# A change to a kernel

A Trainium2 kernel in raw Bass. Each change is traced through the code before it is run; then its result is given, and at the end why.

## The inputs

From the reference program:

~~~python
kernel_name = 'mk_prb_d2_jaxref_r4_bc7f5e'
~~~

The reference program's inputs, by name, type and shape:

~~~text
L0_attn_x: float32 [16, 512, 256]
L0_attn_Wq: float32 [256, 1024]
L0_attn_Wk: float32 [256, 256]
L0_attn_Wv: float32 [256, 256]
L0_attn_Wo: float32 [1024, 256]
L0_attn_polarity_direction: float32 [16]
L0_attn_gtp_gamma: float32 [16]
L0_ffn_g1: float32 [256]
L0_ffn_w_qkv: float32 [256, 768]
L0_ffn_w_o: float32 [256, 256]
L0_ffn_g2: float32 [256]
L0_ffn_w_router: float32 [256, 8]
L0_ffn_w1: float32 [8, 256, 512]
L0_ffn_w2: float32 [8, 512, 256]
L1_attn_w_qkv: float32 [768, 256]
L1_attn_w_out: float32 [256, 256]
L1_attn_b_out: float32 [256]
L1_ffn_W_r: float32 [256, 256]
L1_ffn_W_k: float32 [256, 256]
L1_ffn_W_v: float32 [256, 256]
L1_ffn_mu_r: float32 [256]
L1_ffn_mu_k: float32 [256]
~~~

## The kernel

This version passes the check below. Parts that the changes do not touch are left out, as marked.

~~~python
from contextlib import ExitStack
import concourse.bass as bass
from concourse import mybir
F32 = mybir.dt.float32
BF16 = mybir.dt.bfloat16
F16 = mybir.dt.float16
I32 = mybir.dt.int32
U32 = mybir.dt.uint32
ALU = mybir.AluOpType
ACT = mybir.ActivationFunctionType
AX = mybir.AxisListType
P = 128
B, T, D = 16, 512, 256
NT = T // P
NC = D // P
HS, DS = 16, 16
HQ, HKV, DH = 16, 4, 64
E, FFN, CAP = 8, 512, 320
NEG = -1.0e9
ROOT = 8.0
LN_EPS, RMS_EPS = 1e-5, 1e-6
MASK = -1.0e30
QUERY = "hhhmml"
KEY = "hmlhmh"
class Room:
    pass
# ... lines 27 to 33 stand in the diff
            return ctx.enter_context(nc.sbuf_tensor("moe_" + name, shape, dt))
        numbers = []
        def sem(name):
            v = ctx.enter_context(nc.semaphore("moe_" + name))
            numbers.append(v.num)
# ... lines 39 to 47 stand in the diff
        rank = sb("rank", [P, T], F32)
        zero = sb("zero", [P, T], F32)
        slot = sb("slot", [P, T], F32)
# ... lines 51 to 306 stand in the diff
        self.filled = [0] * len(banks)
        self.total = 0
        self.at, self.order = {}, {}
    def take(self, key, k):
        self.at[key] = (k, self.filled[k])
        self.filled[k] += 1
        return self.banks[k], self.free[k], self.filled[k] - 1
    def full(self, key, last):
        self.total += 1
        self.order[key] = self.total
        last.then_inc(self.ready, 1)
# ... lines 318 to 324 left out
def layer0(nc, a, x1_d, xf_d, gt_d, bias_d, K):
    ctx = ExitStack()
    with ctx:
        def sb(name, shape, dt):
            return ctx.enter_context(nc.sbuf_tensor("l0_" + name, shape, dt))
        def ps(name, shape, dt):
            return ctx.enter_context(nc.psum_tensor("l0_" + name, shape, dt))
        numbers = []
        def sem(name):
            v = ctx.enter_context(nc.semaphore("l0_" + name))
            numbers.append(v.num)
            return v
# ... lines 337 to 339 left out
        FIRST, LAST = -FRAME, B * FRAME + 64
# ... lines 341 to 343 left out
        ident, ident_b, minus_half = K.ident, K.ident_b, K.minus_half
        bank = [ps(f"bank{i}", [P, 512], F32) for i in range(8)]
        S, MAXT, TB, OT = bank[0:2], bank[2], bank[4:6], bank[6]
# ... lines 347 to 353 left out
        w_r = sb("w_r", [P, NC, E], F32)
# ... lines 355 to 399 left out
        s.loaded, s.setup, s.setup_a, s.pol_loaded, s.bias_kept = (sem(n) for n in ("loaded", "setup", "setup_a", "pol_loaded", "bias_kept"))
        s.scores_ready, s.max_ready, s.split, s.max_turned, s.max_placed, s.t_ready, s.exp_ready, s.pv_ready, s.out_copied = (
            sem(n) for n in ("scores_ready", "max_ready", "split", "max_turned", "max_placed", "t_ready", "exp_ready", "pv_ready", "out_copied"))
# ... lines 403 to 415 left out
        s.exp8, s.link, s.router, s.gt_stored, s.x1_stored = (sem(n) for n in ("exp8", "link", "router", "gt_stored", "x1_stored"))
        lo, hi = K.sem_range(numbers)
# ... lines 418 to 423 left out
        with nc.Block() as block:
# ... lines 425 to 449 left out
            def _(pool):
# ... lines 451 to 459 left out
                nc.gpsimd.affine_select(out=ones_of[:, :], in_=ones_of[:, :], compare_op=ALU.is_ge, fill=0.0, base=-96, pattern=[[-3, H]],
                                        channel_multiplier=1).then_inc(s.setup, 1)
# ... lines 462 to 465 left out
                nc.gpsimd.affine_select(out=ones_of[:, :], in_=ones_of[:, :], compare_op=ALU.is_ge, fill=0.0, base=98, pattern=[[3, H]],
                                        channel_multiplier=-1).then_inc(s.setup, 1)
# ... lines 468 to 472 left out
            def _(dve):
                ramp, ramp_pos, decay, causal01 = (arena[:, k, :] for k in range(4))
                dve.wait_ge(s.setup, 12)
                dve.wait_ge(s.pol_loaded, 32)
                nc.vector.tensor_scalar(ramp_pos, ramp, 0.0, None, ALU.max)
                nc.vector.tensor_scalar(causal01, ramp, 0.0, None, ALU.is_ge)
                nc.vector.tensor_scalar(gamma[:, :], gamma[:, :], 1e-4, -1.0, ALU.max, ALU.mult)
                nc.vector.tensor_scalar(pol[:, :], pol[:, :], -1.0, 1.0, ALU.max, ALU.min).then_inc(s.setup, 1)
                dve.wait_ge(s.setup, 13)
                nc.vector.tensor_scalar(pol[:, :], pol[:, :], -ROOT / T, None, ALU.mult).then_inc(s.setup, 1)
                dve.wait_ge(s.setup, BIAS_FROM)
                n = BIAS_FROM
                for h in range(HQ):
                    dve.wait_ge(s.setup_a, h + 1)
                    nc.vector.tensor_tensor(decay, decay, causal01, ALU.mult).then_inc(s.setup, 1)
                    dve.wait_ge(s.setup, n + 1)
                    nc.vector.tensor_scalar(decay, decay, -1.0, -NEG * ROOT, ALU.add, ALU.mult).then_inc(s.setup, 1)
                    dve.wait_ge(s.setup, n + 2)
                    if h > 3:
                        dve.wait_ge(s.bias_kept, 16 * (h // 2 - 1))
                    nc.vector.scalar_tensor_tensor(bias[:, h // 2 % 2, h % 2, :], ramp_pos, pol[:, h:h + 1], decay, ALU.mult, ALU.add).then_inc(s.setup, 1)
                    n += 3
            @block.scalar
            def _(act):
                for h in range(HQ):
                    act.wait_ge(s.setup, BIAS_FROM + 3 * h)
                    nc.scalar.activation(arena[:, 2, :], arena[:, 1, :], ACT.Exp, scale=gamma[:, h:h + 1]).then_inc(s.setup_a, 1)
        nc.all_engine_barrier(sems_to_clear=range(lo, hi))
        with nc.Block() as block:
            @block.tensor
            def _(pe):
# ... lines 504 to 568 left out
                def values_g(b, g, k):
# ... lines 570 to 578 left out
                    last = 2 * k + 1
# ... lines 580 to 585 left out
                def fill_proj0(b, m, e, d, k):
# ... lines 587 to 593 left out
                    ins = nc.tensor.matmul(W.bank(key)[:, :], w0[:, d, (2 * m + e) * P:(2 * m + e + 1) * P], xnT[:, d, :], start=d == 0, stop=d == NC - 1)
                    if d == NC - 1:
                        W.full(key, ins)
                def fill_v0(b, t, k):
# ... lines 598 to 601 left out
                    for d in range(NC):
                        ins = nc.tensor.matmul(W.bank(key)[:, (t % 2) * D:(t % 2 + 1) * D], xnT[:, d, t * P:(t + 1) * P], w0[:, d, 1280:1536],
# ... lines 604 to 606 left out
                def fill_wo(b, t, part, k):
# ... lines 608 to 613 left out
                    for g in (2 * part, 2 * part + 1):
                        ins = nc.tensor.matmul(W.bank(key)[:, (t % 2) * D:(t % 2 + 1) * D], outT[:, g, t * P:(t + 1) * P], wo0[:, g, :], start=g == 0, stop=g == 7)
                    if t % 2 and part == 3:
                        W.full(key, ins)
                def fill_xrT(c, half, k):
# ... lines 619 to 621 left out
                    for t in range(NT):
                        ins = nc.tensor.transpose(to[:, t * P:(t + 1) * P], xr[:, t, half * P:(half + 1) * P], ident[:, :])
                    W.full(("xrT", c, half), ins)
                def fill_xnT(c, half, k):
# ... lines 626 to 628 left out
                    for t in range(NT):
                        ins = nc.tensor.transpose(to[:, t * P:(t + 1) * P], xn[c % 2][:, t, half * P:(half + 1) * P], ident[:, :])
                    W.full(("xnT", c, half), ins)
                def fill_qk(c, j, d, k):
# ... lines 633 to 639 left out
                    ins = nc.tensor.matmul(W.bank(key)[:, :], w_qkv[:, d, j * P:(j + 1) * P], projT[:, d, :], start=d == 0, stop=d == NC - 1)
# ... lines 641 to 809 left out
                def link(ins):
                    ins.then_inc(s.link, 1)
                    steps[0] += 1
                    dve.wait_ge(s.link, steps[0])
# ... lines 814 to 1370 left out
        nc.all_engine_barrier(sems_to_clear=range(lo, hi))
def layer1(nc, a, x1_d, out_d, K):
    ctx = ExitStack()
    with ctx:
        def sb(name, shape, dt):
            return ctx.enter_context(nc.sbuf_tensor("l1_" + name, shape, dt))
        def ps(name, shape, dt):
            return ctx.enter_context(nc.psum_tensor("l1_" + name, shape, dt))
        numbers = []
        def sem(name):
            v = ctx.enter_context(nc.semaphore("l1_" + name))
            numbers.append(v.num)
            return v
# ... lines 1384 to 1388 left out
        ident, ident_b, minus_half = K.ident, K.ident_b, K.minus_half
        bank = [ps(f"bank{i}", [P, 512], F32) for i in range(8)]
        S, TB, OT, MAXT = bank[0:2], bank[2:4], bank[4], bank[5]
# ... lines 1392 to 1412 left out
        gate = sb("gate", [P, NT, D], F32)
# ... lines 1414 to 1420 left out
        turned = [[sb(f"turned{s_}{k}", [P, T], F32) for k in range(4)] for s_ in range(2)]
# ... lines 1422 to 1428 left out
        s.loaded, s.setup = sem("loaded"), sem("setup")
# ... lines 1430 to 1436 left out
        s.stored = [sem("stored0"), sem("stored1")]
        lo, hi = K.sem_range(numbers)
# ... lines 1439 to 1448 left out
            def _(sp):
                sp.wait_ge(s.setup, 1)
                v = a["w_out"].rearrange("(g i d) n -> i d g n", g=4, i=4)
                for i in range(4):
                    sp.dma_start(w_o[32 * i:32 * i + DS, :, :], v[i]).then_inc(s.loaded, 16)
                sp.dma_start(w_qkv[:, :, :], a["w_qkv1"].rearrange("(c p) n -> p c n", p=P)).then_inc(s.loaded, 16)
                for k, n in enumerate(("W_r", "W_k", "W_v")):
                    sp.dma_start(w_rkv[:, k, :, :], a[n].rearrange("(c p) n -> p c n", p=P)).then_inc(s.loaded, 16)
                sp.dma_start(cos[:, :], a["cos_1"]).then_inc(s.loaded, 16)
                sp.dma_start(sin[:, :], a["sin_1"]).then_inc(s.loaded, 16)
                sp.dma_start(mu[:, 0, :], a["mu_r"].rearrange("(c p) -> p c", p=P), allow_slow_non_contiguous=True).then_inc(s.loaded, 16)
                sp.dma_start(mu[:, 1, :], a["mu_k"].rearrange("(c p) -> p c", p=P), allow_slow_non_contiguous=True).then_inc(s.loaded, 16)
                sp.dma_start(b_out[:, :], a["b_out"].partition_broadcast(P)).then_inc(s.loaded, 16)
                sp.wait_ge(s.loaded, 16 * 13)
            @block.gpsimd
            def _(pool):
                nc.gpsimd.memset(w_o[:, :, :], 0.0).then_inc(s.setup, 1)
                nc.gpsimd.memset(ones_of[:, :], 1.0).then_inc(s.setup, 1)
                pool.wait_ge(s.setup, 2)
                nc.gpsimd.affine_select(out=ones_of[:, :], in_=ones_of[:, :], compare_op=ALU.is_ge, fill=0.0, base=-96, pattern=[[-3, H]],
                                        channel_multiplier=1).then_inc(s.setup, 1)
                pool.wait_ge(s.setup, 3)
                nc.gpsimd.affine_select(out=ones_of[:, :], in_=ones_of[:, :], compare_op=ALU.is_ge, fill=0.0, base=98, pattern=[[3, H]],
                                        channel_multiplier=-1).then_inc(s.setup, 1)
                pool.wait_ge(s.setup, 4)
                for k in range(2):
                    for g in range(HS // H):
                        nc.gpsimd.tensor_copy(ks[k][96:128, g * H:(g + 1) * H, :], ones_of[96:128, :].unsqueeze(2).to_broadcast([32, H, T])).then_inc(s.setup, 1)
                pool.wait_ge(s.setup, 12)
                for k in range(2):
                    nc.gpsimd.memset(vpad[k][:, :, :, :], 1.0)
                nc.gpsimd.memset(max_parts[:, :, :], 0.0)
                nc.gpsimd.memset(xnT[:, :, 0:1], 0.0)
            @block.vector
            def _(dve):
                dve.wait_ge(s.loaded, 16 * 13)
                nc.vector.tensor_scalar(one_mu[:, :, :], mu[:, :, :], -1.0, 1.0, ALU.mult, ALU.add)
        nc.all_engine_barrier(sems_to_clear=range(lo, hi))
        with nc.Block() as block:
# ... lines 1488 to 1867 left out
            def _(pool):
                def split(q):
# ... lines 1870 to 1872 left out
                    rest = max_rest[:, q % 2, :]
# ... lines 1874 to 1889 left out
                def rest(c, a2):
# ... lines 1891 to 1894 left out
                def low(c, a2):
                    w = turned[a2]
                    for e in range(2):
                        pool.wait_ge(s.mid_done, 4 * c + 2 * a2 + e + 1)
                        nc.gpsimd.tensor_tensor(parts[2 * a2 + e][:, 2, :], w[2 + e][:, :], parts[2 * a2 + e][:, 1, :], ALU.subtract).then_inc(s.low_done, 1)
                def widen(b, g):
                    pool.wait_ge(*W.emptied(("sums", b, g)))
                    nc.gpsimd.tensor_copy(wide[:, g % 2, :].rearrange("p (u d) -> p u d", d=32),
                                          recip[:, g % 2, :].unsqueeze(2).to_broadcast([P, NT * H, 32])).then_inc(s.widened, 1)
                def square(c, k):
                    pool.wait_ge(*W.emptied(("key", c, k)))
                    nc.gpsimd.tensor_tensor(prevT[:, 1, k, :], prevT[:, 0, k, :], prevT[:, 0, k, :], ALU.mult).then_inc(s.key_done, 1)
                def sigmoid(c, half):
                    g = gate[:, 2 * half:2 * half + 2, :]
                    pool.wait_ge(*W.emptied(("rec", c, half)))
                    nc.gpsimd.tensor_scalar(g, g, 0.5, 0.5, ALU.mult, ALU.add).then_inc(s.gate_done, 1)
                def sum_up(c, half):
                    to = total[c % 2][:, 2 * half:2 * half + 2, :]
                    pool.wait_ge(*W.emptied(("val", c, half)))
                    if c > 1:
                        pool.wait_ge(s.stored[c % 2], 16 * (c // 2))
                    nc.gpsimd.tensor_tensor(to, gate[:, 2 * half:2 * half + 2, :], x[c % 2][:, 2 * half:2 * half + 2, :], ALU.add).then_inc(s.summed, 1)
                def add_bias(c, half):
                    to = total[c % 2][:, 2 * half:2 * half + 2, :]
                    pool.wait_ge(s.summed, 2 * c + half + 1)
                    nc.gpsimd.tensor_tensor(to, to, b_out[:, :].unsqueeze(1).to_broadcast([P, 2, D]), ALU.add).then_inc(s.total_ready, 1)
                for n in range(FIRST, LAST):
# ... lines 1922 to 1933 left out
                    if there(c):
                        if r == 8:
                            rotate(c, 0)
                        if r == 13:
                            rest(c, 0)
# ... lines 1939 to 1942 left out
                        if r == 23:
                            rest(c, 1)
# ... lines 1945 to 1957 left out
            @block.sync
            def _(sp):
                def load_x(c):
                    wait(sp, s.summed, 2 * (c - 1))
                    sp.dma_start(x[c % 2][:, :, :], x1_d[c * T:(c + 1) * T, :].rearrange("(t p) d -> p t d", p=P)).then_inc(s.x_loaded[c % 2], 16)
                def stack(c, part, side):
                    done = (s.high_done, s.mid_done, s.low_done)[part]
                    to, order = ((qs, QUERY), (ks, KEY))[side]
                    for e in range(2):
                        sp.wait_ge(done, 4 * c + 2 * side + e + 1)
                        for slot in range(6):
                            if order[slot] == "hml"[part]:
                                row = DS * slot + DS // 2 * e
                                sp.dma_start(to[c % 2][row:row + DS // 2, :, :], parts[2 * side + e][:, part, :]).then_inc(s.stacked[c % 2], 16)
                def store(b):
                    for half in range(2):
                        sp.wait_ge(*W.emptied(("out", b, half)))
                    sp.dma_start(out_d[b:b + 1].rearrange("b (t p) d -> p (b t) d", p=P), total[b % 2][:, :, :]).then_inc(s.stored[b % 2], 16)
                load_x(0)
                for f in range(-1, B + 1):
# ... lines 1978 to 1982 left out
                        for side in range(2):
                            for part in range(3):
                                stack(c, part, side)
                    if there(f - 1):
                        store(f - 1)
                sp.wait_ge(s.stored[0], 16 * (B // 2))
                sp.wait_ge(s.stored[1], 16 * (B // 2))
def two_layers(nc, a, out_d):
# ... lines 1991 to 1996 stand in the diff
        ident = ctx.enter_context(nc.sbuf_tensor("ident", [P, P], F32))
# ... lines 1998 to 2008 stand in the diff
            def _(pool):
                nc.gpsimd.memset(minus_half[:, :], -0.5)
                nc.gpsimd.memset(ident[:, :], 0.0).then_inc(made, 1)
                pool.wait_ge(made, 1)
                nc.gpsimd.affine_select(out=ident[:, :], in_=ident[:, :], compare_op=ALU.not_equal, fill=1.0, base=0,
                                        pattern=[[-1, P]], channel_multiplier=1).then_inc(made, 1)
                pool.wait_ge(made, 2)
                nc.gpsimd.tensor_copy(ident_b[:, :], ident[:, :]).then_inc(made, 1)
            @block.sync
# ... lines 2018 to 2028 stand in the diff
    f = np.float32
    pos = np.arange(T, dtype=f)
    def angles(freq):
        return (pos[:, None] * freq[None, :].astype(f)).astype(f)
    half0 = DH // 2
    tables = {}
    for n, freq in (("0", f(1.0) / np.power(f(10000.0), np.arange(half0, dtype=f) / f(half0))),
                    ("c", np.power(f(10000.0), f(-2.0) * (np.arange(DS // 2, dtype=f) / f(DS)))),
                    ("1", f(1.0) / np.power(f(10000.0), np.arange(0, DS, 2, dtype=f) / f(DS)))):
        ang = angles(freq).T
        ang = np.tile(np.repeat(ang, 2, axis=0), (2, 1)) if n == "0" else np.repeat(ang, HS, axis=0)
        tables["cos_" + n] = np.ascontiguousarray(np.cos(ang).astype(f))
        tables["sin_" + n] = np.ascontiguousarray(np.sin(ang).astype(f))
    return tables
# ... lines 2043 to 2058 left out
def tokens_by_row(x):
    import numpy as np
    return np.ascontiguousarray(x.reshape(B, NT, P, D).transpose(0, 2, 1, 3))
# ... lines 2062 to 2064 left out
def kernel(**inputs):
# ... lines 2066 to 2071 left out
    arrays = {
# ... lines 2073 to 2075 left out
        "w1": lay("L0_ffn_w1"), "w2": lay("L0_ffn_w2"), "w_qkv1": pairs_apart(lay("L1_attn_w_qkv", True), False), "w_out": lay("L1_attn_w_out", True),
# ... lines 2077 to 2081 left out
    a = {n: nc.dram_tensor("in_" + n, v.shape, F32, kind="ExternalInput").ap() for n, v in arrays.items()}
# ... lines 2083 to 2086 left out
~~~

## The check

Each version is built for the chip and then run in the instruction-level simulator with its race detector on. The run must end, and the outputs must be finite and agree with the reference within bounds. A version can fail by a data race, a semaphore race, a deadlock, NaN or inf, wrong values, a read of memory that it has not written, or a refusal by the build. The simulator fills memory that was never written with NaN and refuses most reads of bytes that still belong to an earlier tile.

## Change 1, to the kernel above

~~~diff
--- before.py
+++ after.py
@@ -27,7 +27,7 @@
 def wait(eng, sem, n):
     if n > 0:
         eng.wait_ge(sem, n)
-def experts(nc, a, x1_d, xf_d, gt_d, K):
+def experts(nc, a, x1_d, xf_d, gt_d, list_d, K):
     ctx = ExitStack()
     with ctx:
         def sb(name, shape, dt):
@@ -39,9 +39,13 @@
             return v
         bank = [ctx.enter_context(nc.psum_tensor(f"moe_bank{i}", [P, 512], F32)) for i in range(8)]
         ident = K.ident
-        PICKS = 16
         C = B
-        BITS = 30
+        COLS = NT * C
+        ROUNDS, TOP_BIT = 15, 28
+        LOW = 16
+        HIGH = CAP // LOW
+        sizes = [P, P, CAP - 2 * P]
+        AHEAD = 2
         gates = sb("gates", [P, T], F32)
         hit = sb("hit", [P, T], F32)
         equal = sb("equal", [P, T], F32)
@@ -51,256 +55,265 @@
         same = sb("same", [P, P], F32)
         before = sb("before", [P, P], F32)
         found = sb("found", [P, 1], I32)
-        trial = sb("trial", [P, 1], I32)
-        bit_f = sb("bit_f", [P, 1], F32)
-        bit_i = sb("bit_i", [P, 1], I32)
+        trial = sb("trial", [P, 3], I32)
+        bits_f = sb("bits_f", [P, ROUNDS, 3], F32)
+        bits_i = sb("bits_i", [P, ROUNDS, 3], I32)
         kept = sb("kept", [P, 1], I32)
-        count = sb("count", [P, 1], F32)
+        passed = sb("passed", [P, 3], F32)
+        reached = sb("reached", [P, 1], F32)
+        count = sb("count", [P, 3], F32)
         left = sb("left", [P, 1], F32)
-        slotT = sb("slotT", [P, NT, P], F32)
+        slot_i = sb("slot_i", [P, NT, P], I32)
+        low_i = sb("low_i", [P, NT, P], I32)
+        slot_low = sb("slot_low", [P, NT, P], F32)
+        slot_high = sb("slot_high", [P, NT, P], F32)
         gateT = sb("gateT", [P, NT, P], F32)
-        rest = sb("rest", [P, NT, P], F32)
-        facts = sb("facts", [P, NT, P, 6], BF16)
-        slot_e = sb("slot_e", [P, NT, C], F32)
-        facts_e = sb("facts_e", [P, NT, C, 6], BF16)
-        iota_slot = sb("iota_slot", [P, CAP], F16)
+        token = sb("token", [P, NT, C], F32)
+        lows = sb("lows", [P, LOW], F32)
+        highs = sb("highs", [P, HIGH], F32)
+        is_high = sb("is_high", [P, 2, NT, C, HIGH], F32)
+        is_low = sb("is_low", [P, NT, C, LOW], F32)
+        record = sb("record", [P, 2, NT, C, LOW, 2], F32)
+        table = sb("table", [P, 2, LOW * 2], F32)
+        chosen = sb("chosen", [P, E, 3, 2], F32)
         spare = sb("spare", [P, 3], F32)
-        pick = sb("pick", [P, PICKS, CAP], BF16)
-        got = sb("got", [P, 3, 6], F32)
-        tok = sb("tok", [P, 3], F32)
-        gate_next = sb("gate_next", [P, 3], F32)
-        rows_next = sb("rows_next", [P, 2, 3], F32)
-        gate = sb("gate", [P, 3], F32)
-        unused = sb("unused", [P, 3], F32)
-        idx_in = sb("idx_in", [P, 3], U32)
-        idx_out = sb("idx_out", [P, 3], U32)
-        w1 = sb("w1", [P, NC, FFN], F32)
-        w2 = sb("w2", [P, FFN // P, D], F32)
-        xe = sb("xe", [P, 3, D], F32)
+        absent = sb("absent", [P, 3], F32)
+        idx_in = sb("idx_in", [P, E, 3], U32)
+        idx_out = sb("idx_out", [P, E, 3], U32)
+        w1 = sb("w1", [P, E, NC, FFN], F32)
+        w2 = sb("w2", [P, E, FFN // P, D], F32)
+        xe = sb("xe", [P, 2, 3, D], F32)
         xeT = sb("xeT", [P, NC, CAP], F32)
         hT = sb("hT", [P, FFN // P, CAP], F32)
-        ye = sb("ye", [P, 3, D], F32)
-        sizes = [P, P, CAP - 2 * P]
-        loaded, stored, pool_step, dve_step = sem("loaded"), sem("stored"), sem("pool_step"), sem("dve_step")
-        counted, totals, turned, spread = sem("counted"), sem("totals"), sem("turned"), sem("spread")
-        searched, picked, used, idx_ready = (sem(n) for n in ("searched", "picked", "used", "idx_ready"))
+        ye = sb("ye", [P, 2, 3, D], F32)
+        loaded, cleared, setup, step = sem("loaded"), sem("cleared"), sem("setup"), sem("step")
+        counted, totals, turned, asked = sem("counted"), sem("totals"), sem("turned"), sem("asked")
+        tables_ready, picked, table_copied = sem("tables_ready"), sem("picked"), sem("table_copied")
+        list_out = [sem(f"list_out{e}") for e in range(E)]
+        list_in = [sem(f"list_in{e}") for e in range(E)]
+        weights = [sem(f"weights{e}") for e in range(E)]
+        idx_ready = sem("idx_ready")
+        gathered = [sem("gathered0"), sem("gathered1")]
+        added = [sem(f"added{e}") for e in range(E)]
         xeT_ready, xeT_copied, h_ready, h_done, y_ready, y_done = (
             sem(n) for n in ("xeT_ready", "xeT_copied", "h_ready", "h_done", "y_ready", "y_done"))
-        weights = sem("weights")
         lo, hi = K.sem_range(numbers)
-        gathered, added = K.gathered, K.added
+        FT = FFN // P
+        def h_bank(f):
+            return bank[4 + f % 3]
+        def y_bank(st):
+            return bank[5 + st]
         with nc.Block() as block:
             @block.sync
             def _(sp):
                 sp.dma_start(gates[:, :], gt_d.rearrange("e (c q) -> (e c) q", c=C)).then_inc(loaded, 16)
-                sp.wait_ge(pool_step, 1)
+                sp.wait_ge(setup, 1)
                 for st in range(3):
-                    sp.dma_start(x1_d[B * T + st * P:B * T + st * P + sizes[st], :], zero[0:sizes[st], 0:D]).then_inc(stored, 16)
-                sp.wait_ge(stored, 48)
+                    sp.dma_start(x1_d[B * T + st * P:B * T + st * P + sizes[st], :], zero[0:sizes[st], 0:D]).then_inc(cleared, 16)
+                for e in range(E):
+                    sp.dma_start(w1[:, e, :, :], a["w1"][e].rearrange("(c p) f -> p c f", p=P)).then_inc(weights[e], 16)
+                    sp.dma_start(w2[:, e, :, :], a["w2"][e].rearrange("(c p) f -> p c f", p=P)).then_inc(weights[e], 16)
+                for e in range(E):
+                    sp.wait_ge(table_copied, e + 1)
+                    sp.dma_start(list_d[e].rearrange("(h l) n -> h (l n)", l=LOW), table[0:HIGH, e % 2, :]).then_inc(list_out[e], 16)
+                    sp.wait_ge(list_out[e], 16)
+                    sp.dma_start(chosen[:, e, 0:2, :], list_d[e, 0:2 * P].rearrange("(s p) n -> p s n", p=P)).then_inc(list_in[e], 16)
+                    sp.dma_start(chosen[0:sizes[2], e, 2, :], list_d[e, 2 * P:CAP]).then_inc(list_in[e], 16)
+                for e in range(E):
+                    sp.wait_ge(weights[e], 32)
+                    sp.wait_ge(list_in[e], 32)
             @block.gpsimd
             def _(pool):
-                nc.gpsimd.memset(zero[:, :], 0.0).then_inc(pool_step, 1)
-                nc.gpsimd.memset(same[:, :], 1.0).then_inc(pool_step, 1)
-                pool.wait_ge(pool_step, 2)
+                def gather(e):
+                    pool.wait_ge(idx_ready, e + 1)
+                    wait(pool, xeT_ready, e - 1)
+                    for st in range(3):
+                        q = sizes[st]
+                        nc.gpsimd.indirect_dma_start(out=xe[0:q, e % 2, st, :], out_offset=None, in_=xf_d.rearrange("b t d -> (b t) d"),
+                                                     in_offset=bass.IndirectOffsetOnAxis(ap=idx_in[0:q, e, st:st + 1], axis=0)).then_inc(gathered[e % 2], 16)
+                def scatter(e):
+                    if e == 0:
+                        pool.wait_ge(cleared, 48)
+                    else:
+                        pool.wait_ge(added[e - 1], 48)
+                    for st in range(3):
+                        q = sizes[st]
+                        pool.wait_ge(y_done, 3 * e + st + 1)
+                        nc.gpsimd.indirect_dma_start(out=x1_d, out_offset=bass.IndirectOffsetOnAxis(ap=idx_out[0:q, e, st:st + 1], axis=0),
+                                                     in_=ye[0:q, e % 2, st, :], in_offset=None, compute_op=ALU.add).then_inc(added[e], 16)
+                nc.gpsimd.memset(zero[:, :], 0.0).then_inc(setup, 1)
+                nc.gpsimd.memset(same[:, :], 1.0).then_inc(setup, 1)
+                for r in range(ROUNDS):
+                    for k in range(3):
+                        nc.gpsimd.memset(bits_f[:, r, k:k + 1], float((k + 1) << (TOP_BIT - 2 * r)))
+                nc.gpsimd.memset(found[:, :], 0).then_inc(setup, 1)
+                pool.wait_ge(setup, 3)
+                nc.gpsimd.tensor_copy(bits_i[:, :, :], bits_f[:, :, :]).then_inc(setup, 1)
                 v = same[:, :].rearrange("p (e c) -> p e c", c=C)
                 nc.gpsimd.affine_select(out=v, in_=v, compare_op=ALU.is_ge, fill=0.0, base=0, pattern=[[-C, E], [0, C]],
-                                        channel_multiplier=1).then_inc(pool_step, 1)
-                pool.wait_ge(pool_step, 3)
+                                        channel_multiplier=1).then_inc(setup, 1)
+                pool.wait_ge(setup, 5)
                 nc.gpsimd.affine_select(out=v, in_=v, compare_op=ALU.is_ge, fill=0.0, base=C - 1, pattern=[[C, E], [0, C]],
-                                        channel_multiplier=-1).then_inc(pool_step, 1)
-                pool.wait_ge(pool_step, 4)
+                                        channel_multiplier=-1).then_inc(setup, 1)
+                pool.wait_ge(setup, 6)
                 nc.gpsimd.affine_select(out=before[:, :], in_=same[:, :], compare_op=ALU.is_gt, fill=0.0, base=0, pattern=[[1, P]],
                                         channel_multiplier=-1)
-                nc.gpsimd.iota(iota_slot[:, :], [[1, CAP]], base=0, channel_multiplier=0, allow_small_or_imprecise_dtypes=True)
-                nc.gpsimd.iota(spare[:, :], [[P, 3]], base=B * T, channel_multiplier=1, allow_small_or_imprecise_dtypes=True)
-                nc.gpsimd.iota(facts[:, :, :, 0].rearrange("p r (e c) -> p r e c", c=C), [[1, NT], [0, E], [NT, C]], base=0,
-                               channel_multiplier=0, allow_small_or_imprecise_dtypes=True)
-                nc.gpsimd.iota(facts[:, :, :, 1], [[0, NT], [0, P]], base=0, channel_multiplier=1, allow_small_or_imprecise_dtypes=True)
-                nc.gpsimd.memset(facts[:, :, :, 5], 1.0).then_inc(pool_step, 1)
+                nc.gpsimd.iota(lows[:, :], [[1, LOW]], base=0, channel_multiplier=0, allow_small_or_imprecise_dtypes=True)
+                nc.gpsimd.iota(highs[:, :], [[LOW, HIGH]], base=0, channel_multiplier=0, allow_small_or_imprecise_dtypes=True)
+                nc.gpsimd.iota(spare[:, :], [[P, 3]], base=B * T + 1, channel_multiplier=1, allow_small_or_imprecise_dtypes=True)
+                nc.gpsimd.iota(token[:, :, :], [[P, NT], [T, C]], base=1, channel_multiplier=1, allow_small_or_imprecise_dtypes=True)
+                nc.gpsimd.memset(chosen[:, :, :, :], 0.0).then_inc(setup, 1)
+                for e in range(AHEAD):
+                    gather(e)
+                for e in range(E):
+                    scatter(e)
+                    if e + AHEAD < E:
+                        gather(e + AHEAD)
+                pool.wait_ge(added[E - 1], 48)
             @block.vector
             def _(dve):
                 steps = [0]
                 def link(ins):
-                    ins.then_inc(dve_step, 1)
+                    ins.then_inc(step, 1)
                     steps[0] += 1
-                    dve.wait_ge(dve_step, steps[0])
-                nc.vector.memset(found[:, :], 0)
-                link(nc.vector.memset(bit_f[:, :], float(1 << (BITS - 1))))
+                    dve.wait_ge(step, steps[0])
+                def tables(e):
+                    mine = slice(e * C, (e + 1) * C)
+                    wait(dve, picked, e - 1)
+                    nc.vector.tensor_tensor(is_high[:, e % 2, :, :, :], slot_high[:, :, mine].unsqueeze(3).to_broadcast([P, NT, C, HIGH]),
+                                            highs[:, :].unsqueeze(1).unsqueeze(1).to_broadcast([P, NT, C, HIGH]), ALU.is_equal)
+                    link(nc.vector.tensor_tensor(is_low[:, :, :, :], slot_low[:, :, mine].unsqueeze(3).to_broadcast([P, NT, C, LOW]),
+                                                 lows[:, :].unsqueeze(1).unsqueeze(1).to_broadcast([P, NT, C, LOW]), ALU.is_equal))
+                    nc.vector.tensor_tensor(record[:, e % 2, :, :, :, 0], is_low[:, :, :, :], token[:, :, :].unsqueeze(3).to_broadcast([P, NT, C, LOW]), ALU.mult)
+                    nc.vector.tensor_tensor(record[:, e % 2, :, :, :, 1], is_low[:, :, :, :], gateT[:, :, mine].unsqueeze(3).to_broadcast([P, NT, C, LOW]),
+                                            ALU.mult).then_inc(tables_ready, 1)
+                def indices(e):
+                    dve.wait_ge(list_in[e], 32)
+                    number = chosen[:, e, :, 0]
+                    link(nc.vector.scalar_tensor_tensor(absent[:, :], number, 0.5, spare[:, :], ALU.is_lt, ALU.mult))
+                    nc.vector.tensor_scalar(idx_in[:, e, :], number, -1.0, 0.0, ALU.add, ALU.max)
+                    nc.vector.scalar_tensor_tensor(idx_out[:, e, :], absent[:, :], -1.0, number, ALU.add, ALU.add).then_inc(idx_ready, 1)
                 dve.wait_ge(loaded, 16)
-                with dve.Fori(0, BITS) as i:
-                    per = 5
-                    nc.vector.tensor_copy(bit_i[:, :], bit_f[:, :]).then_inc(searched, 1)
-                    dve.wait_ge(searched, per * i + 1)
-                    nc.vector.tensor_tensor(trial[:, :], found[:, :], bit_i[:, :], ALU.bitwise_or).then_inc(searched, 1)
-                    dve.wait_ge(searched, per * i + 2)
-                    nc.vector.tensor_scalar(hit[:, :], gates[:, :], trial[:, :].bitcast(F32), 0.0, ALU.is_ge, ALU.add,
-                                            accum_out=count[:, 0:1]).then_inc(counted, 1)
-                    dve.wait_ge(totals, i + 1)
-                    nc.vector.tensor_scalar(kept[:, :], bank[0][:, 0:1], float(CAP), bit_f[:, 0:1], ALU.is_ge, ALU.mult).then_inc(searched, 1)
-                    dve.wait_ge(searched, per * i + 3)
-                    nc.vector.tensor_tensor(found[:, :], found[:, :], kept[:, :], ALU.bitwise_or).then_inc(searched, 1)
-                    dve.wait_ge(searched, per * i + 4)
-                    nc.vector.tensor_scalar(bit_f[:, :], bit_f[:, :], 0.5, None, ALU.mult).then_inc(searched, 1)
-                    dve.wait_ge(searched, per * i + 5)
+                dve.wait_ge(setup, 4)
+                for r in range(ROUNDS):
+                    link(nc.vector.tensor_tensor(trial[:, :], found[:, :].to_broadcast([P, 3]), bits_i[:, r, :], ALU.bitwise_or))
+                    for k in range(3):
+                        m = nc.vector.tensor_scalar(hit[:, :], gates[:, :], trial[:, k:k + 1].bitcast(F32), 0.0, ALU.is_ge, ALU.add, accum_out=count[:, k:k + 1])
+                    m.then_inc(counted, 1)
+                    dve.wait_ge(totals, r + 1)
+                    link(nc.vector.tensor_scalar(passed[:, :], bank[r % 2][:, 0:3], float(CAP), 0.0, ALU.is_ge, ALU.add, accum_out=reached[:, 0:1]))
+                    link(nc.vector.tensor_scalar(kept[:, :], reached[:, :], bits_f[:, r, 0:1], None, ALU.mult))
+                    link(nc.vector.tensor_tensor(found[:, :], found[:, :], kept[:, :], ALU.bitwise_or))
                 limit = found[:, :].bitcast(F32)
                 link(nc.vector.tensor_scalar(hit[:, :], gates[:, :], limit, 0.0, ALU.is_gt, ALU.add, accum_out=count[:, 0:1]))
                 link(nc.vector.tensor_scalar(equal[:, :], gates[:, :], limit, None, ALU.is_equal))
-                link(nc.vector.tensor_tensor_scan(rank[:, :], equal[:, :], zero[:, :], 0.0, ALU.add, ALU.add))
-                dve.sem_inc(spread, 1)
-                dve.wait_ge(totals, BITS + 1)
+                nc.vector.tensor_tensor_scan(rank[:, :], equal[:, :], zero[:, :], 0.0, ALU.add, ALU.add).then_inc(asked, 1)
+                dve.wait_ge(asked, 1)
+                dve.wait_ge(totals, ROUNDS + 1)
                 link(nc.vector.tensor_scalar(left[:, :], bank[1][:, 0:1], -1.0, float(CAP), ALU.mult, ALU.add))
                 link(nc.vector.tensor_tensor(left[:, :], left[:, :], bank[1][:, 1:2], ALU.subtract))
                 link(nc.vector.scalar_tensor_tensor(equal[:, :], rank[:, :], left[:, 0:1], equal[:, :], ALU.is_le, ALU.mult))
                 link(nc.vector.tensor_tensor(hit[:, :], hit[:, :], equal[:, :], ALU.add))
-                link(nc.vector.tensor_tensor_scan(rank[:, :], hit[:, :], zero[:, :], 0.0, ALU.add, ALU.add))
-                dve.sem_inc(spread, 1)
-                dve.wait_ge(totals, BITS + 2)
+                nc.vector.tensor_tensor_scan(rank[:, :], hit[:, :], zero[:, :], 0.0, ALU.add, ALU.add).then_inc(asked, 1)
+                dve.wait_ge(asked, 2)
+                dve.wait_ge(totals, ROUNDS + 2)
                 link(nc.vector.tensor_copy(left[:, :], bank[2][:, 0:1]))
                 link(nc.vector.scalar_tensor_tensor(slot[:, :], rank[:, :], left[:, 0:1], hit[:, :], ALU.add, ALU.mult))
-                link(nc.vector.tensor_scalar(slot[:, :], slot[:, :], -1.0, None, ALU.add))
-                dve.sem_inc(spread, 1)
+                nc.vector.tensor_scalar(slot[:, :], slot[:, :], -1.0, None, ALU.add).then_inc(asked, 1)
                 dve.wait_ge(turned, 1)
-                dve.wait_ge(pool_step, 5)
-                nc.vector.tensor_copy(slotT[:, :, :], bank[3][:, :].rearrange("p (r e) -> p r e", r=NT))
-                link(nc.vector.tensor_copy(gateT[:, :, :], bank[4][:, :].rearrange("p (r e) -> p r e", r=NT)))
-                link(nc.vector.tensor_copy(facts[:, :, :, 2], gateT[:, :, :]))
-                link(nc.vector.tensor_tensor(rest[:, :, :], gateT[:, :, :], facts[:, :, :, 2], ALU.subtract))
-                link(nc.vector.tensor_copy(facts[:, :, :, 3], rest[:, :, :]))
-                link(nc.vector.tensor_tensor(facts[:, :, :, 4], rest[:, :, :], facts[:, :, :, 3], ALU.subtract))
+                dve.wait_ge(setup, 7)
+                nc.vector.tensor_copy(gateT[:, :, :], bank[4][:, :].rearrange("p (r e) -> p r e", r=NT))
+                link(nc.vector.tensor_copy(slot_i[:, :, :], bank[3][:, :].rearrange("p (r e) -> p r e", r=NT)))
+                link(nc.vector.tensor_scalar(low_i[:, :, :], slot_i[:, :, :], LOW - 1, None, ALU.bitwise_and))
+                link(nc.vector.tensor_copy(slot_low[:, :, :], low_i[:, :, :]))
+                link(nc.vector.tensor_tensor(slot_high[:, :, :], bank[3][:, :].rearrange("p (r e) -> p r e", r=NT), slot_low[:, :, :], ALU.subtract))
+                for e in range(AHEAD):
+                    tables(e)
+                for e in range(E):
+                    indices(e)
+                    if e + AHEAD < E:
+                        tables(e + AHEAD)
             @block.tensor
             def _(pe):
-                pe.wait_ge(pool_step, 5)
-                with pe.Fori(0, BITS) as i:
-                    pe.wait_ge(counted, i + 1)
-                    nc.tensor.matmul(bank[0][:, 0:1], same[:, :], count[:, 0:1], start=True, stop=True).then_inc(totals, 1)
-                pe.wait_ge(spread, 1)
+                def choose(e, first, last):
+                    if e >= E:
+                        return
+                    if first == 0:
+                        pe.wait_ge(tables_ready, e + 1)
+                        wait(pe, table_copied, e - 1)
+                    for k in range(first, last):
+                        r, c = k % NT, k // NT
+                        m = nc.tensor.matmul(bank[e % 2][0:HIGH, 0:2 * LOW], is_high[:, e % 2, r, c, :], record[:, e % 2, r, c, :, :].rearrange("p l n -> p (l n)"),
+                                             start=k == 0, stop=k == COLS - 1)
+                    if last == COLS:
+                        m.then_inc(picked, 1)
+                pe.wait_ge(setup, 7)
+                for r in range(ROUNDS):
+                    pe.wait_ge(counted, r + 1)
+                    nc.tensor.matmul(bank[r % 2][:, 0:3], same[:, :], count[:, :], start=True, stop=True).then_inc(totals, 1)
+                pe.wait_ge(asked, 1)
                 nc.tensor.matmul(bank[1][:, 0:1], same[:, :], count[:, 0:1], start=True, stop=True)
                 nc.tensor.matmul(bank[1][:, 1:2], before[:, :], rank[:, T - 1:T], start=True, stop=True).then_inc(totals, 1)
-                pe.wait_ge(spread, 2)
+                pe.wait_ge(asked, 2)
                 nc.tensor.matmul(bank[2][:, 0:1], before[:, :], rank[:, T - 1:T], start=True, stop=True).then_inc(totals, 1)
-                pe.wait_ge(spread, 3)
+                pe.wait_ge(asked, 3)
                 for r in range(NT):
                     nc.tensor.transpose(bank[3][:, r * P:(r + 1) * P], slot[:, r * P:(r + 1) * P], ident[:, :])
                     m = nc.tensor.transpose(bank[4][:, r * P:(r + 1) * P], gates[:, r * P:(r + 1) * P], ident[:, :])
                 m.then_inc(turned, 1)
-        nc.all_engine_barrier(sems_to_clear=range(lo, hi))
-        def choose_dve(dve, e):
-            steps = [0]
-            def link(ins):
-                ins.then_inc(dve_step, 1)
-                steps[0] += 1
-                dve.wait_ge(dve_step, steps[0])
-            nc.vector.tensor_copy(slot_e[:, :, :], slotT[:, :, bass.ds(e * C, C)])
-            link(nc.vector.tensor_copy(facts_e[:, :, :, :], facts[:, :, bass.ds(e * C, C), :]))
-            for k in range(NT * C):
-                r, c = k % NT, k // NT
-                wait(dve, used, k - PICKS + 1)
-                nc.vector.tensor_scalar(pick[:, k % PICKS, :], iota_slot[:, :], slot_e[:, r, c:c + 1], None, ALU.is_equal).then_inc(picked, 1)
-            dve.wait_ge(used, NT * C)
-            for st in range(3):
-                m = nc.vector.tensor_copy(got[0:sizes[st], st, :], bank[st][0:sizes[st], 0:6])
-            link(m)
-            for sl, q in ((slice(0, 2), P), (slice(2, 3), sizes[2])):
-                v = got[0:q, sl, :]
-                row_in, row_out = rows_next[0:q, 0, sl], rows_next[0:q, 1, sl]
-                link(nc.vector.scalar_tensor_tensor(row_in, v[..., 0], float(P), v[..., 1], ALU.mult, ALU.add))
-                link(nc.vector.tensor_scalar(unused[0:q, sl], v[..., 5], -1.0, 1.0, ALU.mult, ALU.add))
-                link(nc.vector.tensor_tensor(unused[0:q, sl], unused[0:q, sl], spare[0:q, sl], ALU.mult))
-                link(nc.vector.tensor_tensor(row_out, row_in, unused[0:q, sl], ALU.add))
-                link(nc.vector.tensor_tensor(tok[0:q, sl], v[..., 2], v[..., 3], ALU.add))
-                link(nc.vector.tensor_tensor(gate_next[0:q, sl], tok[0:q, sl], v[..., 4], ALU.add))
-        def choose_pe(pe, steps):
-            for k in steps:
-                r, c = k % NT, k // NT
-                pe.wait_ge(picked, k + 1)
-                for st in range(3):
-                    q = sizes[st]
-                    m = nc.tensor.matmul(bank[st][0:q, 0:6], pick[:, k % PICKS, st * P:st * P + q], facts_e[:, r, c, :], start=k == 0, stop=k == NT * C - 1)
-                m.then_inc(used, 1)
-        with nc.Block() as block:
-            @block.gpsimd
-            def _(pool):
-                nc.gpsimd.memset(rows_next[:, :, :], 0.0)
-                nc.gpsimd.memset(gate_next[:, :], 0.0).then_inc(pool_step, 1)
-            @block.vector
-            def _(dve):
-                dve.wait_ge(pool_step, 1)
-                choose_dve(dve, 0)
-            @block.tensor
-            def _(pe):
-                choose_pe(pe, range(NT * C))
-        nc.all_engine_barrier(sems_to_clear=range(lo, hi))
-        with nc.Fori(0, E) as e:
-            with nc.Block() as block:
-                @block.sync
-                def _(sp):
-                    sp.dma_start(w1[:, :, :], a["w1"][bass.ds(e, 1)].rearrange("e (c p) f -> p (e c) f", p=P)).then_inc(weights, 16)
-                    sp.dma_start(w2[:, :, :], a["w2"][bass.ds(e, 1)].rearrange("e (c p) f -> p (e c) f", p=P)).then_inc(weights, 16)
-                    sp.wait_ge(weights, 32)
-                @block.vector
-                def _(dve):
-                    nc.vector.tensor_copy(idx_in[:, :], rows_next[:, 0, :])
-                    nc.vector.tensor_copy(idx_out[:, :], rows_next[:, 1, :])
-                    nc.vector.tensor_copy(gate[:, :], gate_next[:, :]).then_inc(idx_ready, 1)
-                    dve.wait_ge(idx_ready, 1)
-                    choose_dve(dve, (e + 1) % E)
-                @block.scalar
-                def _(act):
-                    act.wait_ge(xeT_ready, 1)
-                    for c in range(NC):
-                        nc.scalar.copy(xeT[:, c, :], bank[3 + c][:, 0:CAP]).then_inc(xeT_copied, 1)
-                    for f in range(FFN // P):
-                        act.wait_ge(h_ready, f + 1)
-                        nc.scalar.activation(hT[:, f, :], bank[5 + f % 3][:, 0:CAP], ACT.Relu).then_inc(h_done, 1)
-                    act.wait_ge(idx_ready, 1)
-                    for st in range(3):
-                        q = sizes[st]
-                        act.wait_ge(y_ready, st + 1)
-                        nc.scalar.activation(ye[0:q, st, :], bank[3 + st][0:q, 0:D], ACT.Copy, scale=gate[0:q, st:st + 1]).then_inc(y_done, 1)
-                @block.gpsimd
-                def _(pool):
-                    pool.wait_ge(idx_ready, 1)
-                    for st in range(3):
-                        q = sizes[st]
-                        nc.gpsimd.indirect_dma_start(out=xe[0:q, st, :], out_offset=None, in_=xf_d.rearrange("b t d -> (b t) d"),
-                                                     in_offset=bass.IndirectOffsetOnAxis(ap=idx_in[0:q, st:st + 1], axis=0)).then_inc(gathered, 16)
-                    for st in range(3):
-                        q = sizes[st]
-                        pool.wait_ge(y_done, st + 1)
-                        nc.gpsimd.indirect_dma_start(out=x1_d, out_offset=bass.IndirectOffsetOnAxis(ap=idx_out[0:q, st:st + 1], axis=0),
-                                                     in_=ye[0:q, st, :], in_offset=None, compute_op=ALU.add).then_inc(added, 16)
-                    pool.wait_ge(added, 48 * e + 48)
-                @block.tensor
-                def _(pe):
-                    steps = iter(range(NT * C))
-                    def choose(n):
-                        choose_pe(pe, [k for _, k in zip(range(n), steps)])
-                    choose(16)
-                    pe.wait_ge(gathered, 48 * e + 48)
+                for e in range(AHEAD):
+                    choose(e, 0, COLS)
+                for e in range(E):
+                    pe.wait_ge(gathered[e % 2], 48 * (e // 2 + 1))
+                    wait(pe, y_done, 3 * e)
                     for st in range(3):
                         q = sizes[st]
                         for c in range(NC):
-                            m = nc.tensor.transpose(bank[3 + c][:, st * P:st * P + q], xe[0:q, st, c * P:(c + 1) * P], ident[0:q, 0:q])
+                            m = nc.tensor.transpose(bank[2 + c][:, st * P:st * P + q], xe[0:q, e % 2, st, c * P:(c + 1) * P], ident[0:q, 0:q])
                     m.then_inc(xeT_ready, 1)
-                    choose(8)
-                    pe.wait_ge(xeT_copied, NC)
-                    pe.wait_ge(weights, 32)
-                    for f in range(FFN // P):
+                    choose(e + AHEAD, 0, 16)
+                    pe.wait_ge(xeT_copied, NC * (e + 1))
+                    pe.wait_ge(weights[e], 32)
+                    for f in range(FT):
                         if f == 3:
-                            pe.wait_ge(h_done, 1)
+                            pe.wait_ge(h_done, FT * e + 1)
                         for c in range(NC):
-                            m = nc.tensor.matmul(bank[5 + f % 3][:, 0:CAP], w1[:, c, f * P:(f + 1) * P], xeT[:, c, :], start=c == 0, stop=c == NC - 1)
+                            m = nc.tensor.matmul(h_bank(f)[:, 0:CAP], w1[:, e, c, f * P:(f + 1) * P], xeT[:, c, :], start=c == 0, stop=c == NC - 1)
                         m.then_inc(h_ready, 1)
-                        choose(7)
-                    pe.wait_ge(h_done, FFN // P)
+                        if f < 3:
+                            choose(e + AHEAD, 16 * (f + 1), 16 * (f + 2))
                     for st in range(3):
                         q = sizes[st]
-                        for f in range(FFN // P):
-                            m = nc.tensor.matmul(bank[3 + st][0:q, 0:D], hT[:, f, st * P:st * P + q], w2[:, f, :], start=f == 0, stop=f == FFN // P - 1)
+                        for f in range(FT):
+                            pe.wait_ge(h_done, FT * e + (FT if st > 0 else max(f, 1 + st) + 1))
+                            m = nc.tensor.matmul(y_bank(st)[0:q, 0:D], hT[:, f, st * P:st * P + q], w2[:, e, f, :], start=f == 0, stop=f == FT - 1)
                         m.then_inc(y_ready, 1)
-                        choose(7)
-                    choose(NT * C)
-            nc.all_engine_barrier(sems_to_clear=range(lo, hi))
+            @block.scalar
+            def _(act):
+                def copy_table(e):
+                    act.wait_ge(picked, e + 1)
+                    if e > 1:
+                        act.wait_ge(list_out[e - 2], 16)
+                    nc.scalar.copy(table[0:HIGH, e % 2, :], bank[e % 2][0:HIGH, 0:2 * LOW]).then_inc(table_copied, 1)
+                for e in range(AHEAD):
+                    copy_table(e)
+                for e in range(E):
+                    act.wait_ge(xeT_ready, e + 1)
+                    for c in range(NC):
+                        nc.scalar.copy(xeT[:, c, :], bank[2 + c][:, 0:CAP]).then_inc(xeT_copied, 1)
+                    for f in range(FT):
+                        act.wait_ge(h_ready, FT * e + f + 1)
+                        nc.scalar.activation(hT[:, f, :], h_bank(f)[:, 0:CAP], ACT.Relu).then_inc(h_done, 1)
+                    if e + AHEAD < E:
+                        copy_table(e + AHEAD)
+                    act.wait_ge(list_in[e], 32)
+                    if e > 1:
+                        act.wait_ge(added[e - 2], 48)
+                    for st in range(3):
+                        q = sizes[st]
+                        act.wait_ge(y_ready, 3 * e + st + 1)
+                        nc.scalar.activation(ye[0:q, e % 2, st, :], y_bank(st)[0:q, 0:D], ACT.Copy, scale=chosen[0:q, e, st, 1:2]).then_inc(y_done, 1)
+        nc.all_engine_barrier(sems_to_clear=range(lo, hi))
 class Ring:
     def __init__(self, banks, ready, free):
         self.banks, self.ready, self.free = banks, ready, free
@@ -1991,6 +2004,7 @@
     x1_d = nc.dram_tensor("x1", (B * T + CAP, D), F32).ap()
     xf_d = nc.dram_tensor("xf", (B, T, D), F32).ap()
     gt_d = nc.dram_tensor("gt", (E, B * T), F32).ap()
+    list_d = nc.dram_tensor("list", (E, CAP, 2), F32).ap()
     bias_d = nc.dram_tensor("bias", (HQ // 2, P, 2 * T), F32).ap()
     ctx = ExitStack()
     with ctx:
@@ -1998,11 +2012,8 @@
         ident_b = ctx.enter_context(nc.sbuf_tensor("ident_b", [P, P], BF16))
         scratch = ctx.enter_context(nc.sbuf_tensor("scratch", [P, P], F32))
         minus_half = ctx.enter_context(nc.sbuf_tensor("minus_half", [P, NT], F32))
-        gathered = ctx.enter_context(nc.semaphore("gathered"))
-        added = ctx.enter_context(nc.semaphore("added"))
         made = ctx.enter_context(nc.semaphore("made"))
         K = Room()
-        K.gathered, K.added = gathered, added
         K.ident, K.ident_b, K.scratch, K.minus_half = ident, ident_b, scratch, minus_half
         with nc.Block() as block:
             @block.gpsimd
@@ -2018,11 +2029,11 @@
             def _(sp):
                 sp.wait_ge(made, 3)
         def sem_range(numbers):
-            assert min(numbers) > max(made.num, gathered.num, added.num)
+            assert min(numbers) > made.num
             return min(numbers), max(numbers) + 1
         K.sem_range = sem_range
         layer0(nc, a, x1_d[0:B * T, :].rearrange("(b t) d -> b t d", b=B), xf_d, gt_d, bias_d, K)
-        experts(nc, a, x1_d, xf_d, gt_d, K)
+        experts(nc, a, x1_d, xf_d, gt_d, list_d, K)
         layer1(nc, a, x1_d, out_d, K)
 def rotary_tables():
     import numpy as np
~~~

### Trace

1. Hunks in order.
 - `experts` gains `list_d`, and the constants become `COLS`=64, `ROUNDS`=15, `LOW`=16, `HIGH`=20, `AHEAD`=2.
 - Buffers: three trials per search round; `slot_low`, `slot_high`, `is_high`, `is_low`, `record`, `table` and `chosen` replace the bf16 `pick`/`facts`. `w1`/`w2` hold all experts; `xe`/`ye` have two slots.
 - Semaphores: per-expert `list_out`, `list_in`, `weights`, `added`; two `gathered`; counters for the rest.
 - Body: one unrolled Block replaces the set-up Block, the first-choice Block and the `Fori` over experts with its barrier.
 - `two_layers`: DRAM `list_d`; the kernel-wide `gathered`/`added` go, as does their part of the assert.

2. Space per partition. `w1` 8·2·512·4 = 32 KiB and `w2` 32 KiB. `record` 16, `is_high` 10, `is_low` 4, five [NT,P] buffers 10, six [P,T] buffers 12, `xe`+`ye` 12, `xeT`+`hT` 7.5, the rest about 3. The sum is near 139 KiB, below the 208 KiB that the Trainium skill gives. About 52 semaphores are taken. The room suffices.

3. Pool set-up. `setup` rises only on Pool: zero 1, same 2, found 3, `bits_i` 4, first select 5, second 6, `chosen` memset 7. The `bits_f` memsets precede the `found` memset, and the copy waits for 3. The first select reads `same`, complete by 3. DVE's `wait_ge(setup, 4)` covers `found`, `bits_f`, `bits_i` and `zero`. Its later wait for 7 covers `lows`, `highs`, `spare`, `token`. SP's wait for 1 covers `zero`. PE's wait for 7 covers `same` and `before`.

4. Search values. Round 0 tries 1, 2 and 3 shifted by 28; round 14 shifts by 0. All 30 bits of the old search are covered, and the products are exact in fp32. The count falls as the trial rises, so `reached` is 0 to 3, and `reached * bits_f[:, r, 0:1]` equals the largest passing trial's new bits. OR into `found` has clear low bits beneath it. The values agree with the one-bit search.

5. Search order. PE writes `bank[r % 2][:, 0:3]` after `counted` r+1; DVE reads it after `totals` r+1 and rewrites `count` only after that. Round 14 uses bank 0. The later `bank[1]` matmuls wait for `asked` 1, after round 13's read. Three `tensor_scalar` calls in a row write `hit` with no wait between: is that a race? Nothing reads the intermediate `hit`. VectorE is strict FIFO, and the Trainium skill's VectorE page has the next op start only when the pipe is empty, while its warning there is about read-after-write. Each instruction writes its own `count` column, and `counted` rises on the third. What the detector does with a write-after-write on one queue is not printed; by the chip's order it holds. The suspicion stays small.

6. Slots. An unchosen token has slot -1: `-1 & 15` is 15, and `slot_high` is -1-15 = -16, which equals none of 0, 16, ..., 304. Slot 319 gives 15 and 304. The immediate `LOW - 1` goes with a bitwise op on I32; the skill says that a raw-bit immediate is a 32-bit pattern, and an integer literal supplies it if the builder encodes it as an integer. That encoding is not visible, a small risk. `slot_high` takes one PSUM input and one SBUF input, which is legal. `slot_i`, `low_i` and `slot_low` are each linked before their reader.

7. `token` is r·128 + c·512 + p + 1, at most 8192, matching gates partition e·16+c and column r·128+p. `choose` runs k=0..63 with r=k%4, c=k//4, so every (r, c) occurs once. lhsT is [128, 20], rhs [128, 32], output [20, 32] in one bank. Entry (h, l) gets token and gate of slot 16h+l, one nonzero contribution. `"(h l) n -> h (l n)"` writes that layout, and `"(s p) n -> p s n"` reads slot s·128+p. The last 64 go to `chosen[0:64, e, 2, :]`. Operands have three free dims after the partition, the same count that `s3s3d3_tt` gives.

8. DRAM round trip. SP waits `table_copied` e+1, writes, waits `list_out[e]` 16, then reads into `chosen` on `list_in[e]`, two DMAs, and readers wait for 32. The `chosen` memset is ordered before those DMAs through `setup` 7, `tables_ready`, `picked`, `table_copied`. Rows 64 to 127 of column 2 stay 0.0, so DVE reads no NaN there.

9. Table buffers. `tables(e)` waits `picked` e-1, which is choose(e-2), the last user of its slot: tables(2) waits 1, tables(7) waits 6. `is_low` has one slot, and tables(1) rewrites it after tables(0)'s two reads with no semaphore wait tied to them. `absent` is similar between indices(6) and indices(7). Both are write-after-read on one VectorE queue, where a later op does not start before the earlier has drained; RAW is linked everywhere. `choose(e)` waits `table_copied` e-1, so bank e%2 has been copied out. `copy_table(e)` waits `list_out[e-2]` before reusing `table`.

10. Indices. With number n ≥ 1, `absent` is 0, `idx_in` and `idx_out` are n-1. With 0, `idx_in` is 0 and `idx_out` is B·T+1+p+128s-1, inside the spare rows. For the unused partitions of st=2 nothing is passed, since `0:q` cuts at 64.

11. Gather and scatter. gather(e) waits `xeT_ready` e-1, so `xe[e % 2]` was transposed by expert e-2. PE waits 48·(e//2+1): 48 for 0 and 1, 96 for 2, 192 for 7; gather(e+2) is issued only after PE passed the earlier wait, so increments do not mix. scatter(e) waits `added[e-1]` 48, so accumulations of different experts do not overlap; scatter(0) waits `cleared` 48. Inside one expert the rows are distinct. ACT waits `added[e-2]` before rewriting `ye`.

12. PSUM. Choice banks 0 and 1, transposes 2 and 3, h 4, 5, 6, 4, y 5, 6, 7. The transposes of expert e wait `y_done` 3e, which also covers all of ACT's older bank reads for that expert. Could h f=3 overwrite bank 4 unread? It waits `h_done` 4e+1. Could y st=0 hit bank 5 before f=1 is read? Its first wait is 4e+2, by `max(f, 1 + st) + 1`; f=2 and f=3 wait 4e+3 and 4e+4. The other two st values wait 4e+4. `xeT` is rewritten after `xeT_ready` e+1, behind the earlier h matmuls in PE order; `hT` likewise behind the y matmuls.

13. Deadlock by hand. choose(0) and choose(1) run before any list; ACT copies both; SP makes lists 0 and 1; DVE runs indices(0), then tables(2), which needs `picked` 1, already met. Pool gathers 0, then 1 after indices(1), then scatters 0. PE's first trip chooses column sets 0-16, 16-32, 32-48, 48-64 of expert 2 and raises `picked` 3 at f=2. ACT's copy_table(2) after f=3 then passes. In trip 3, choose(5) needs tables(5), which needs indices(3) and `picked` 4, both earlier. In trips 6 and 7 `choose` returns at once and DVE and ACT skip too. No cycle.

14. End. Pool waits `added[7]`, PE every `gathered`, SP all `weights` and `list_in`, so no increment is in flight when the barrier clears the range. `made` alone now precedes the range, matching the assert.

15. Weighing. No certain fault was found. The riskiest new access is the accumulating scatter to `x1_d` across experts with the barrier gone, closed by `pool.wait_ge(added[e - 1], 48)`. Residual doubt lies in the same-queue rewrites of `hit`, `is_low` and `absent` and the integer immediate. The forecast is a pass.

Verdict before the run: it passes the check (chance of passing: 80 in 100).

### Result

The version failed with a data race.

~~~text
RaceCondition: Single-core race (core 0)
WRITE(moe_hit) without proper synchronization with prior op WRITE(moe_hit) which is DVE instruction #5559, but this WRITE is only synchronized with DVE instructions through #5558.
Prior Instruction I-51938 : DVE TensorScalarPtr wait:S[moe_step]>=1 out=[dt.float32@moe_hit_set:[[512, 128], [1, 512]], dt.float32@moe_count_set:[[3, 128], [1, 1]]] in=[dt.float32@moe_gates_set:[[512, 128], [1, 512]], dt.float32@moe_trial_set:[[3, 128], [1, 1]], 0] op0=AluOpType.is_ge reverse0=False op1=AluOpType.add reverse1=False apply_transpose=False is_tensor_scalar_addr=False is_scalar_tensor_tensor=False is_tensor_tensor_scan=False negate_second_output=False 
Current Instruction I-51939 : DVE TensorScalarPtr out=[dt.float32@moe_hit_set:[[512, 128], [1, 512]], dt.float32@moe_count_set+1:[[3, 128], [1, 1]]] in=[dt.float32@moe_gates_set:[[512, 128], [1, 512]], dt.float32@moe_trial_set+1:[[3, 128], [1, 1]], 0] op0=AluOpType.is_ge reverse0=False op1=AluOpType.add reverse1=False apply_transpose=False is_tensor_scalar_addr=False is_scalar_tensor_tensor=False is_tensor_tensor_scan=False negate_second_output=False 
~~~

## Why change 1 failed

Another version passed the same check. Against the failing version:

~~~diff
--- before.py
+++ after.py
@@ -72,12 +72,12 @@
         lows = sb("lows", [P, LOW], F32)
         highs = sb("highs", [P, HIGH], F32)
         is_high = sb("is_high", [P, 2, NT, C, HIGH], F32)
-        is_low = sb("is_low", [P, NT, C, LOW], F32)
+        is_low = sb("is_low", [P, 2, NT, C, LOW], F32)
         record = sb("record", [P, 2, NT, C, LOW, 2], F32)
         table = sb("table", [P, 2, LOW * 2], F32)
         chosen = sb("chosen", [P, E, 3, 2], F32)
         spare = sb("spare", [P, 3], F32)
-        absent = sb("absent", [P, 3], F32)
+        absent = sb("absent", [P, E, 3], F32)
         idx_in = sb("idx_in", [P, E, 3], U32)
         idx_out = sb("idx_out", [P, E, 3], U32)
         w1 = sb("w1", [P, E, NC, FFN], F32)
@@ -182,23 +182,23 @@
                     wait(dve, picked, e - 1)
                     nc.vector.tensor_tensor(is_high[:, e % 2, :, :, :], slot_high[:, :, mine].unsqueeze(3).to_broadcast([P, NT, C, HIGH]),
                                             highs[:, :].unsqueeze(1).unsqueeze(1).to_broadcast([P, NT, C, HIGH]), ALU.is_equal)
-                    link(nc.vector.tensor_tensor(is_low[:, :, :, :], slot_low[:, :, mine].unsqueeze(3).to_broadcast([P, NT, C, LOW]),
+                    link(nc.vector.tensor_tensor(is_low[:, e % 2, :, :, :], slot_low[:, :, mine].unsqueeze(3).to_broadcast([P, NT, C, LOW]),
                                                  lows[:, :].unsqueeze(1).unsqueeze(1).to_broadcast([P, NT, C, LOW]), ALU.is_equal))
-                    nc.vector.tensor_tensor(record[:, e % 2, :, :, :, 0], is_low[:, :, :, :], token[:, :, :].unsqueeze(3).to_broadcast([P, NT, C, LOW]), ALU.mult)
-                    nc.vector.tensor_tensor(record[:, e % 2, :, :, :, 1], is_low[:, :, :, :], gateT[:, :, mine].unsqueeze(3).to_broadcast([P, NT, C, LOW]),
+                    nc.vector.tensor_tensor(record[:, e % 2, :, :, :, 0], is_low[:, e % 2, :, :, :], token[:, :, :].unsqueeze(3).to_broadcast([P, NT, C, LOW]), ALU.mult)
+                    nc.vector.tensor_tensor(record[:, e % 2, :, :, :, 1], is_low[:, e % 2, :, :, :], gateT[:, :, mine].unsqueeze(3).to_broadcast([P, NT, C, LOW]),
                                             ALU.mult).then_inc(tables_ready, 1)
                 def indices(e):
                     dve.wait_ge(list_in[e], 32)
                     number = chosen[:, e, :, 0]
-                    link(nc.vector.scalar_tensor_tensor(absent[:, :], number, 0.5, spare[:, :], ALU.is_lt, ALU.mult))
+                    link(nc.vector.scalar_tensor_tensor(absent[:, e, :], number, 0.5, spare[:, :], ALU.is_lt, ALU.mult))
                     nc.vector.tensor_scalar(idx_in[:, e, :], number, -1.0, 0.0, ALU.add, ALU.max)
-                    nc.vector.scalar_tensor_tensor(idx_out[:, e, :], absent[:, :], -1.0, number, ALU.add, ALU.add).then_inc(idx_ready, 1)
+                    nc.vector.scalar_tensor_tensor(idx_out[:, e, :], absent[:, e, :], -1.0, number, ALU.add, ALU.add).then_inc(idx_ready, 1)
                 dve.wait_ge(loaded, 16)
                 dve.wait_ge(setup, 4)
                 for r in range(ROUNDS):
                     link(nc.vector.tensor_tensor(trial[:, :], found[:, :].to_broadcast([P, 3]), bits_i[:, r, :], ALU.bitwise_or))
                     for k in range(3):
-                        m = nc.vector.tensor_scalar(hit[:, :], gates[:, :], trial[:, k:k + 1].bitcast(F32), 0.0, ALU.is_ge, ALU.add, accum_out=count[:, k:k + 1])
+                        m = nc.vector.tensor_scalar((hit, equal, rank)[k][:, :], gates[:, :], trial[:, k:k + 1].bitcast(F32), 0.0, ALU.is_ge, ALU.add, accum_out=count[:, k:k + 1])
                     m.then_inc(counted, 1)
                     dve.wait_ge(totals, r + 1)
                     link(nc.vector.tensor_scalar(passed[:, :], bank[r % 2][:, 0:3], float(CAP), 0.0, ALU.is_ge, ALU.add, accum_out=reached[:, 0:1]))
~~~

The search now runs three trials per round: `for k in range(3)` issues `tensor_scalar(hit[:, :], ..., accum_out=count[:, k:k + 1])`, and all three write the whole of `hit`. Only the last gets `m.then_inc(counted, 1)`, and no wait stands between them. The message shows the first pair. I-51938 waits for `S[moe_step]>=1`, the link on `trial` in round 0, and writes `count` column 0. I-51939 has no wait and writes column 1. The second is synchronized only through #5558, while the first write is #5559.

The deciding rule comes from the message: on the Vector engine (DVE) a same-engine overwrite needs a wait or an explicit drain that covers the earlier write. The passing kernel rewrote `hit` once per round, behind `totals`, which follows `counted`.

The repair's `(hit, equal, rank)[k][:, :]` gives each trial its own output. Each buffer is reused only after `totals`. Nothing reads the trial masks, only the separate `count` columns, and the linked `is_gt` instruction rewrites `hit` before its first reader. So for this pair only the checker objects, and the repair silences it. The unwaited back-to-back accumulations remain in the passing version.

The trace in hindsight. Step 5 found the pair, then let it go: "the next op start only when the pipe is empty". The Trainium skill's VectorE page adds that a next op that is not held starts earlier. Under its model these writes share a start quadrant and would probably not be held. FIFO issue was taken as completion. The kernel's own habit of `link` between dependent DVE ops also pointed to a checker that wants a wait. That `hit` is dead there was right, but bears on the values, not on the detector.

Step 9 repeats the error: "a later op does not start before the earlier has drained". `is_low` from tables(0) to tables(1), and `absent` from indices(6) to indices(7), are rewritten with no covering wait; other repeats are covered by an intervening `link`. The checker likely objects to these too (not run). The passing version has neither: `is_low` gets two slots and `absent` one per expert.

Step 15's finding of no certain fault falls with step 5.

To carry over. When one instruction becomes several back to back on the Vector engine, check every output for reuse without a covering wait, including masks that nobody reads. Do not close the pair on queue order: the VectorE page lets an instruction that is not held start early.
